# A change to a kernel

A Trainium2 kernel in Tile for eight cores. Each change is traced through the code before it is run; then its result is given, and at the end why.

## The inputs

From the reference program:

~~~python
kernel_name = 'mk_perceiver_d1_seqx_r4_b5f8c8'
~~~

The reference program's inputs, by name, type and shape, before any split over the cores:

~~~text
x: bfloat16 [64, 32, 256]
ctx_768: bfloat16 [64, 257, 192]
L0_xattn_Wq: bfloat16 [256, 256]
L0_xattn_bq: bfloat16 [256]
L0_xattn_Wk: bfloat16 [192, 256]
L0_xattn_bk: bfloat16 [256]
L0_xattn_Wv: bfloat16 [192, 256]
L0_xattn_bv: bfloat16 [256]
L0_xattn_Wo: bfloat16 [256, 256]
L0_xattn_bo: bfloat16 [256]
L0_attn_W: bfloat16 [256, 256]
L0_attn_proj: bfloat16 [256]
L0_attn_concat_w: bfloat16 [256, 512]
L0_attn_concat_b: bfloat16 [256]
L0_ffn_Wg: bfloat16 [8, 256]
L0_ffn_W1: bfloat16 [8, 1024, 256]
L0_ffn_b1: bfloat16 [8, 1024]
L0_ffn_Wo: bfloat16 [256, 512]
L0_ffn_bo: bfloat16 [256]
~~~

## The kernel

This version passes the check below.

~~~python
import ml_dtypes
import numpy as np
import concourse.bass as bass
import concourse.tile as tile
from concourse import mybir
F32 = mybir.dt.float32
BF = mybir.dt.bfloat16
U32 = mybir.dt.uint32
I32 = mybir.dt.int32
AF = mybir.ActivationFunctionType
OP = mybir.AluOpType
EN = mybir.EngineType
GROUPS = [list(range(8))]
NEG = -1e30
def input_shard_spec():
    ax = ("core_a", "core_b", "hbm")
    return {
        "x": (ax, None, None),
        "ctx_768": (ax, None, None),
        "L0_ffn_W1": (ax, None, None),
        "L0_ffn_b1": (ax, None),
        "L0_ffn_Wo": (ax, None),
        "L0_attn_concat_w": (ax, None),
    }
def _table():
    b = np.zeros((128, 408), np.float32)
    p = np.arange(128)
    def tt(i):
        return 8 * ((i // 8) % 8) + 2 * ((i % 8) // 2) + i // 64
    b[:, 0:128] = np.eye(128)
    b[:, 128:136] = np.where(p[:, None] // 16 == np.arange(8)[None, :], 0.25, 0.0)
    pn = ((p % 32) // 2) * 8 + (p // 32) * 2 + p % 2
    b[p, 136 + pn] = 1.0
    t, al = tt(p), p % 2
    b[:, 264:392] = np.where((t[None, :] < t[:, None]) & (al[None, :] == al[:, None]), 0.0, NEG)
    b[:, 392:396] = np.where((p[:, None] // 16) % 4 == np.arange(4)[None, :], 0.25, 0.0)
    b[:, 396:404] = np.arange(8)[None, :]
    b[:, 404] = -0.5
    b[:, 405] = 1.0
    b[:, 406] = t >= 2
    b[:, 407] = t < 2
    return b.astype(ml_dtypes.bfloat16)
def kernel(tc, ins, outs):
    nc = tc.nc
    x, ctxd = ins["x"], ins["ctx_768"]
    out = outs[0]
    V, S, T, P, SY = nc.vector, nc.scalar, nc.tensor, nc.gpsimd, nc.sync
    btd = nc.inline_tensor(_table(), name="btab")
    with tc.sbuf_pool(name="sb", bufs=1) as sb, tc.sbuf_pool(name="wk", bufs=3) as wk:
        def bank(pool, tag, bufs, dt):
            return pool.tile([128, 512 if dt == F32 else 1024], dt, tag=tag, name=tag, bufs=bufs)
        zf = sb.tile([128, 512], BF, name="zf")
        V.memset(zf[:], 0.0)
        pp1 = tc.psum_pool(name="ps1", bufs=1)
        pp = pp1.__enter__()
        def tp():
            return bank(pp, "D", 3, BF)
        def mm():
            return bank(pp, "D", 3, F32)
        def act():
            return bank(pp, "A", 4, F32)
        fillers = [pp]
        def keep_busy(n, cols=128):
            t = bank(fillers[0], "fill", 1, F32)
            for _ in range(n):
                T.matmul(t[:, 0:cols], zf[:, 0:128], zf[:, 0:cols], start=True, stop=True)
        with tc.manual_schedule(engines={EN.Activation, EN.SP}):
            warm = sb.tile([1, 8], F32, name="warm")
            V.memset(warm[:], 0.0)
            xn = sb.tile([128, 2, 256], BF, name="xn")
            for h in range(2):
                (SY, S)[h].dma_start(out=xn[:, h], in_=x[:, :, :].rearrange("(b s) q c -> s b q c", s=2)[h])
            idb = sb.tile([128, 408], BF, name="idb")
            SY.dma_start(out=idb[:], in_=btd[:, :])
            ident = idb[:, 0:128]
            ind8 = idb[:, 128:136]
            perm = idb[:, 136:264]
            cmask = idb[:, 264:392]
            onec = idb[:, 405:406]
            rows = sb.tile([4, 128], BF, name="rows")
            rows2 = sb.tile([4, 128], BF, name="rows2")
            ctx = sb.tile([128, 8, 384], BF, name="ctx")
            def load_ctx(h):
                SY.dma_start(out=ctx[:, 4 * h:4 * h + 4],
                             in_=ctxd[:, 0:256, :].rearrange("(b s) (p k) c -> s p b (k c)", k=2, s=2)[h])
            wq = sb.tile([128, 2, 256], BF, name="wq")
            S.dma_start(out=wq[:], in_=ins["L0_xattn_Wq"][:, :].rearrange("(k p) n -> p k n", p=128))
            for i, nm in enumerate(("L0_xattn_bq", "L0_xattn_bk")):
                S.dma_start(out=rows[2 * i:2 * i + 2, :], in_=ins[nm][:].rearrange("(a b) -> a b", b=128))
            load_ctx(0)
            wkv1 = sb.tile([128, 2, 2, 256], BF, name="wkv1")
            wkv2 = sb.tile([128, 2, 256], BF, name="wkv2")
            def load_kv(i, nm):
                w = ins[nm][:, :]
                S.dma_start(out=wkv1[:, i], in_=bass.AP(w.tensor, w.offset, [[256, 128], [64 * 256, 2], [1, 256]]))
            load_kv(0, "L0_xattn_Wk")
            ctail = sb.tile([8, 192], BF, name="ctail")
            w1n = sb.tile([128, 2, 4, 256], BF, name="w1n")
            SY.dma_start(out=w1n[:], in_=ins["L0_ffn_W1"][0, :, :].rearrange("(a p h) d -> p a h d", a=2, h=4))
            load_kv(1, "L0_xattn_Wv")
            b1n = sb.tile([128, 2, 4], BF, name="b1n")
            wos = sb.tile([32, 512], BF, name="wos")
            S.dma_start(out=wos[:], in_=ins["L0_ffn_Wo"][:, :])
            cws = sb.tile([32, 512], BF, name="cws")
            S.dma_start(out=cws[:], in_=ins["L0_attn_concat_w"][:, :])
            S.activation(warm[:], warm[:], AF.Exp)
            load_ctx(1)
            wg = sb.tile([8, 256], BF, name="wg")
            def late_loads():
                P.dma_start(out=b1n[:], in_=ins["L0_ffn_b1"][0, :].rearrange("(a p h) -> p a h", a=2, h=4))
                P.dma_start(out=ctail[:], in_=ctxd[:, 256, :])
                for i, nm in enumerate(("L0_xattn_bv", "L0_attn_proj")):
                    P.dma_start(out=rows2[2 * i:2 * i + 2, :], in_=ins[nm][:].rearrange("(a b) -> a b", b=128))
                P.dma_start(out=wg[:], in_=ins["L0_ffn_Wg"][:, :])
            wox = sb.tile([128, 2, 256], BF, name="wox")
            SY.dma_start(out=wox[:], in_=ins["L0_xattn_Wo"][:, :].rearrange("(k p) n -> p k n", p=128))
            brow = sb.tile([128, 3, 256], BF, name="brow")
            wat = sb.tile([128, 2, 256], BF, name="wat")
            def load_brow(i, nm):
                SY.dma_start(out=brow[:, i], in_=ins[nm][:].rearrange("(o n) -> o n", o=1).to_broadcast([128, 256]))
            load_brow(0, "L0_xattn_bo")
            SY.dma_start(out=wat[:], in_=ins["L0_attn_W"][:, :].rearrange("(k p) n -> p k n", p=128))
            load_brow(1, "L0_ffn_bo")
            load_brow(2, "L0_attn_concat_b")
        ft = sb.tile([128, 16], F32, name="ft")
        iota8 = ft[:, 4:12]
        mhalf = sb.tile([128, 1], F32, name="mhalf")
        V.memset(mhalf[:], -0.5)
        def layernorm(src, dst, n):
            st = wk.tile([128, 2, 6], F32, name="st")
            mv = [wk.tile([128, 2], F32, name=f"mv_{i}") for i in range(n)]
            rs = [wk.tile([128, 1], F32, name=f"rs_{i}") for i in range(n)]
            for i in range(n):
                V.bn_stats(st[:, i], src[:, i])
                V.bn_aggr(mv[i][:], st[:, i])
                V.tensor_scalar(mv[i][:, 1:2], mv[i][:, 1:2], 1e-5, None, OP.add)
                P.tensor_tensor(rs[i][:], mv[i][:, 1:2], mhalf[:], OP.pow)
            for i in range(n):
                V.tensor_scalar(dst[:, i], src[:, i], mv[i][:, 0:1], rs[i][:], OP.subtract, OP.mult)
        cols = sb.tile([128, 8], F32, name="cols")
        xl = sb.tile([128, 2, 256], BF, name="xl")
        xlT = sb.tile([128, 2, 256], BF, name="xlT")
        qT = sb.tile([128, 2, 256], BF, name="qT")
        qbd = sb.tile([128, 2, 4, 256], BF, name="qbd")
        def query_norm():
            layernorm(xn, xl, 2)
            V.tensor_copy(ft[:], idb[:, 392:408])
        def query_flip():
            t = tp()
            for s in range(2):
                for k in range(2):
                    T.transpose(t[:, k * 256 + s * 128:k * 256 + s * 128 + 128], xl[:, s, k * 128:k * 128 + 128], ident)
            V.tensor_copy(xlT[:].rearrange("p a b -> p (a b)"), t[:, 0:512])
        qm = []
        def query_proj():
            m = mm()
            qm.append(m)
            for f in range(2):
                for k in range(2):
                    T.matmul(m[:, f * 256:f * 256 + 256], wq[:, k, f * 128:f * 128 + 128], xlT[:, k, :], start=(k == 0), stop=(k == 1))
        def query_store():
            for f in range(2):
                S.activation(qT[:, f], qm[0][:, f * 256:f * 256 + 256], AF.Identity, bias=cols[:, f:f + 1])
        def spread(i):
            V.tensor_copy(wkv2[0:64, i], wkv1[64:128, i, 1])
            V.tensor_copy(wkv2[64:128, i], wkv1[0:64, i, 0])
        def query_blocks():
            for h in range(4):
                V.tensor_scalar(qbd[:, :, h, :], qT[:], ft[:, h:h + 1], None, OP.mult)
        cT1 = sb.tile([128, 2, 8, 128], BF, name="cT1")
        cT2 = sb.tile([128, 8, 128], BF, name="cT2")
        kT = sb.tile([128, 2, 2, 8, 128], BF, name="kT")
        vv = sb.tile([128, 8, 2, 16, 17], BF, name="vv")
        pT = sb.tile([128, 8, 2, 2, 2, 4, 32], BF, name="pT")
        rall = sb.tile([128, 2, 256], BF, name="rall")
        ys = [sb.tile([128, 256], BF, name=f"ys{s}") for s in range(2)]
        def keys(s):
            b0 = 4 * s
            t = tp()
            for k in range(2):
                for b in range(4):
                    T.transpose(t[:, k * 512 + b * 128:k * 512 + b * 128 + 128], ctx[:, b0 + b, k * 256:k * 256 + 128], ident)
            V.tensor_copy(cT1[:, :, b0:b0 + 4, :], t[:].rearrange("p (k b n) -> p k b n", k=2, b=4))
        def keys_mid(s):
            b0 = 4 * s
            t = tp()
            for b in range(4):
                T.transpose(t[:, b * 128:b * 128 + 128], ctx[:, b0 + b, 128:256], ident)
            if s == 0:
                T.transpose(t[:, 512:516], rows[:, :], ident[0:4, 0:4])
                V.tensor_copy(cols[:, 0:4], t[:, 512:516])
                V.tensor_copy(cT2[:, b0:b0 + 4, :], t[:, 0:512].rearrange("p (b n) -> p b n", b=4))
            else:
                V.tensor_copy(cT2[:, b0:b0 + 4, :], t[:, 0:512].rearrange("p (b n) -> p b n", b=4))
        def key_proj(s, f, engs):
            b0 = 4 * s
            ms = [act(), act()]
            for i in range(2):
                for k in range(2):
                    if i == f:
                        T.matmul(ms[k][:], wkv1[:, 0, k, f * 128:f * 128 + 128], cT1[:, k, b0:b0 + 4, :], start=(i == 0), stop=(i == 1))
                    else:
                        T.matmul(ms[k][:], wkv2[64 * k:64 * k + 64, 0, f * 128:f * 128 + 128], cT2[64 * k:64 * k + 64, b0:b0 + 4, :],
                                 start=(i == 0), stop=(i == 1))
            for k in range(2):
                dst, src, bias = kT[:, f, k, b0:b0 + 4, :], ms[k][:].rearrange("p (b n) -> p b n", b=4), cols[:, 2 + f:3 + f]
                if engs[k] is S:
                    S.activation(dst, src, AF.Identity, bias=bias)
                else:
                    V.tensor_scalar(dst, src, bias, None, OP.add)
        def scores(b):
            sc = [act(), act()]
            for k in range(2):
                for f in range(2):
                    for g in range(2):
                        T.matmul(sc[g][:, (2 * k + f) * 128:(2 * k + f) * 128 + 128],
                                 kT[64 * g:64 * g + 64, f, k, b, :],
                                 qbd[64 * g:64 * g + 64, f, :, b * 32:b * 32 + 32], start=True, stop=True)
            for g in range(2):
                S.activation(pT[:, b, g].rearrange("p b c d e -> p (b c d e)"), sc[g][:], AF.Exp)
        def values(b, between=None):
            ms = [mm(), mm()]
            for j in range(2):
                for i in range(2):
                    for k in range(2):
                        o = ms[k][:, j * 256:j * 256 + 256]
                        if i == j:
                            T.matmul(o, cT1[:, k, b + j, :], wkv1[:, 1, k, :], start=(i == 0), stop=(i == 1))
                        else:
                            T.matmul(o, cT2[64 * k:64 * k + 64, b + j, :], wkv2[64 * k:64 * k + 64, 1, :], start=(i == 0), stop=(i == 1))
                if j == 0 and between is not None:
                    scores(between)
            for k in range(2):
                V.tensor_copy(vv[:, b:b + 2, k, :, 0:16], ms[k][:].rearrange("p (b h d) -> p b h d", b=2, h=16))
        oo = [sb.tile([128, 16, 16], BF, name=f"oo{s}") for s in range(2)]
        otl = [sb.tile([128, 16, 17], BF, name=f"otl{s}") for s in range(2)]
        okf = [sb.tile([128, 16], F32, name=f"okf{s}") for s in range(2)]
        oks = [sb.tile([128, 16], F32, name=f"oks{s}") for s in range(2)]
        okc = [sb.tile([128, 1], F32, name=f"okc{s}") for s in range(2)]
        okb = sb.tile([128, 2], BF, name="okb")
        oki = sb.tile([1, 1], I32, name="oki")
        def check():
            m = mm()
            for s in range(2):
                T.matmul(m[0:1, 0:1], okb[:, s:s + 1], onec, start=(s == 0), stop=(s == 1))
            V.tensor_copy(oki[:], m[0:1, 0:1])
        def tail_values(s):
            b0 = 4 * s
            mt = mm()
            T.matmul(mt[:, 0:256], ct1[:, b0:b0 + 4, :], wkv1[:, 1, 0, :], start=True, stop=False)
            T.matmul(mt[:, 0:256], ct2[:, b0:b0 + 4, :], wkv2[0:64, 1, :], start=False, stop=True)
            V.tensor_copy(vtl[:, s], mt[:, 0:256].rearrange("p (h d) -> p h d", h=16))
        vtl = sb.tile([128, 2, 16, 16], F32, name="vtl")
        def tail_weigh(s):
            P.tensor_tensor(otl[s][:, :, 0:16], vtl[:, s], ptl[:, s].unsqueeze(2).to_broadcast([128, 16, 16]), OP.mult)
            P.tensor_copy(otl[s][:, :, 16], ptl[:, s])
        def attend(s):
            b0 = 4 * s
            mo = mm()
            for b in range(4):
                T.matmul(mo[32 * b:32 * b + 32, 0:272], ident[:, 32 * b:32 * b + 32], otl[s][:].rearrange("p h d -> p (h d)"),
                         start=True, stop=False, tile_position=(0, 32 * b))
            for h in range(16):
                f, g, hh = h // 8, (h // 4) % 2, h % 4
                for k in range(2):
                    for b in range(4):
                        T.matmul(mo[32 * b:32 * b + 32, h * 17:h * 17 + 17], pT[:, b0 + b, g, k, f, hh, :], vv[:, b0 + b, k, h, :],
                                 start=False, stop=(h == 15 and k == 1), tile_position=(0, 32 * b))
            mo3 = mo[:, 0:272].rearrange("p (h d) -> p h d", h=16)
            rden = wk.tile([128, 16], F32, name="rden")
            V.reciprocal(rden[:], mo3[:, :, 16])
            V.tensor_scalar(okf[s][:], mo3[:, :, 16], 1e-20, None, OP.is_ge)
            V.scalar_tensor_tensor(oks[s][:], mo3[:, :, 16], 1e30, okf[s][:], OP.is_le, OP.mult, accum_out=okc[s][:])
            V.tensor_tensor(oo[s][:], mo3[:, :, 0:16], rden[:].unsqueeze(2).to_broadcast([128, 16, 16]), OP.mult)
            V.tensor_copy(okb[:, s:s + 1], okc[s][:])
        oTs = [sb.tile([128, 2, 16, 4, 2], BF, name=f"oT{s}") for s in range(2)]
        def project(s):
            t = tp()
            for f in range(2):
                T.transpose(t[:, f * 128:f * 128 + 128], oo[s][:, 8 * f:8 * f + 8, :], ident)
            oT = oTs[s]
            for f in range(2):
                V.tensor_scalar(oT[:, f], t[:, f * 128:f * 128 + 128].rearrange("p (b s a) -> p s b a", b=4, a=2), cols[:, 4 + f:5 + f], None, OP.add)
        def project_out(s):
            oT = oTs[s]
            my = mm()
            for f in range(2):
                T.matmul(my[:, 0:256], oT[:, f], wox[:, f, :], start=(f == 0), stop=False)
            T.matmul(my[:, 0:256], perm, xn[:, s], start=False, stop=True)
            V.tensor_tensor(ys[s][:], my[:, 0:256], brow[:, 0, :], OP.add)
        pack = sb.tile([128, 2304], BF, name="pack")
        w1m = sb.tile([128, 2, 4, 256], BF, name="w1m")
        wall = sb.tile([128, 8, 2304], BF, name="wall")
        def w1_shift():
            for a in range(2):
                for h in range(4):
                    eng = P if a == 1 and h > 1 else V
                    eng.tensor_scalar(w1m[:, a, h], w1n[:, a, h], w1n[:, a, h, 255:256], None, OP.subtract)
            P.tensor_copy(w1m[:, :, :, 255], b1n[:])
        def w1_flip(k):
            t = tp()
            for a in range(2):
                for h in range(4):
                    T.transpose(t[:, a * 512 + h * 128:a * 512 + h * 128 + 128], w1m[:, a, h, k * 128:k * 128 + 128], ident)
            V.tensor_copy(pack[:, k * 1024:k * 1024 + 1024], t[:])
        def small_flip():
            t = tp()
            for c in range(4):
                T.transpose(t[:, c * 32:c * 32 + 32], cws[:, c * 128:c * 128 + 128], ident[0:32, 0:32])
            for h in range(4):
                T.transpose(t[:, 128 + h * 32:160 + h * 32], wos[:].rearrange("d (p h) -> d h p", h=4)[:, h, :], ident[0:32, 0:32])
            V.tensor_copy(pack[:, 2048:2304], t[:, 0:256])
        def send_weights():
            with tc.collective(replica_groups=GROUPS, shared_outs=[wall[:]], sems=1, stream="w") as cc:
                cc.remote_dma_broadcast_einops(wall[:], pack[:], remote_sem=cc.sems[0], repeat="R p f -> S p R f")
                cc.wait_inc(cc.sems[0], 16, acquire=[wall[:]])
        ct1 = sb.tile([128, 8, 32], BF, name="ct1")
        ct2 = sb.tile([64, 8, 32], BF, name="ct2")
        ktl = sb.tile([128, 2, 8], BF, name="ktl")
        prod = sb.tile([128, 2, 8, 32], BF, name="prod")
        ptl = sb.tile([128, 2, 16], F32, name="ptl")
        cts = sb.tile([128, 2, 8], BF, name="cts")
        def tail_flip():
            t2 = tp()
            T.transpose(t2[:, 0:8], ctail[:, 0:128], ident[0:8, 0:8])
            T.transpose(t2[0:64, 8:16], ctail[:, 128:192], ident[0:8, 0:8])
            V.tensor_copy(cts[:, 0], t2[:, 0:8])
            V.tensor_copy(cts[0:64, 1], t2[0:64, 8:16])
            for dst, src in ((ct1[:], cts[:, 0]), (ct2[:], cts[0:64, 1])):
                n = dst.shape[0]
                P.tensor_copy(dst.rearrange("p (s b) q -> p s b q", s=2),
                              src.rearrange("p (b s) -> p s b", s=2).unsqueeze(3).to_broadcast([n, 2, 4, 32]))
        def tail_keys():
            m = mm()
            for f in range(2):
                T.matmul(m[:, f * 8:f * 8 + 8], wkv1[:, 0, 0, f * 128:f * 128 + 128], cts[:, 0], start=True, stop=False)
                T.matmul(m[:, f * 8:f * 8 + 8], wkv2[0:64, 0, f * 128:f * 128 + 128], cts[0:64, 1], start=False, stop=True)
            for f in range(2):
                V.tensor_scalar(ktl[:, f], m[:, f * 8:f * 8 + 8].rearrange("p (b s) -> p s b", s=2), cols[:, 2 + f:3 + f], None, OP.add)
            for f in range(2):
                P.tensor_tensor(prod[:, f], qT[:, f].rearrange("p (b q) -> p b q", q=32),
                                ktl[:, f].unsqueeze(2).to_broadcast([128, 8, 32]), OP.mult)
        def tail_scores():
            m = mm()
            for s in range(2):
                for f in range(2):
                    T.matmul(m[:, s * 16 + f * 8:s * 16 + f * 8 + 8], prod[:, f, 4 * s:4 * s + 4, :], ind8, start=True, stop=True)
            S.activation(ptl[:].rearrange("p s h -> p (s h)"), m[:, 0:32], AF.Exp)
        prep = sb.tile([128, 2, 128], BF, name="prep")
        wgm = sb.tile([8, 256], BF, name="wgm")
        wgT = sb.tile([128, 2, 8], BF, name="wgT")
        def gate_shift():
            V.tensor_scalar(wgm[:], wg[:], wg[:, 255:256], None, OP.subtract)
            V.memset(wgm[:, 255:256], 0.0)
        def small_prep():
            t = tp()
            T.transpose(t[:, 16:20], rows2[:, :], ident[0:4, 0:4])
            for k in range(2):
                T.transpose(t[:, k * 8:k * 8 + 8], wgm[:, k * 128:k * 128 + 128], ident[0:8, 0:8])
            V.tensor_copy(cols[:, 4:8], t[:, 16:20])
            V.tensor_copy(wgT[:].rearrange("p a b -> p (a b)"), t[:, 0:16])
            V.tensor_copy(prep[:], cols[:, 6:8].unsqueeze(2).to_broadcast([128, 2, 128]))
        with tc.manual_schedule(engines={EN.PE, EN.DVE, EN.Activation, EN.Pool}):
            keep_busy(10, 512)
            query_norm()
            late_loads()
            P.memset(vv[:, :, :, :, 16:17], 1.0)
            query_flip()
            spread(0)
            keys(0)
            query_proj()
            keys_mid(0)
            query_store()
            key_proj(0, 0, (S, V))
            query_blocks()
            key_proj(0, 1, (S, S))
            keys(1)
            scores(0)
            spread(1)
            w1_shift()
            keys_mid(1)
            w1_flip(0)
            scores(1)
            w1_flip(1)
            small_flip()
            tail_flip()
            send_weights()
            values(0)
            key_proj(1, 0, (V, V))
            scores(2)
            gate_shift()
            key_proj(1, 1, (V, S))
            scores(3)
            tail_keys()
            values(2, 4)
            tail_scores()
            tail_values(0)
            tail_weigh(0)
            values(4, 5)
            attend(0)
            scores(6)
            tail_values(1)
            tail_weigh(1)
            values(6, 7)
            small_prep()
            project(0)
            attend(1)
            project_out(0)
            project(1)
            check()
            project_out(1)
        good = nc.values_load(oki[0:1, 0:1], min_val=0, max_val=4096)
        with tc.If(good < 4096, preferred_fallthrough_block=False):
            for b in range(8):
                s, bl = b // 4, b % 4
                for f in range(2):
                    for g in range(2):
                        r = slice(64 * g, 64 * g + 64)
                        qc = wk.tile([128, 4, 32], BF, name="qc")
                        V.tensor_copy(qc[r], qbd[r, f, :, b * 32:b * 32 + 32])
                        sc = act()
                        for k in range(2):
                            T.matmul(sc[:, k * 128:k * 128 + 128], qc[r].rearrange("p a b -> p (a b)"), kT[r, f, k, b, :], start=True, stop=True)
                        T.matmul(sc[:, 256:257], qc[r].rearrange("p a b -> p (a b)"), ktl[r, f, b:b + 1], start=True, stop=True)
                        sl = wk.tile([128, 257], F32, name="sl")
                        V.tensor_scalar(sl[:], sc[:, 0:257], 10000.0, -10000.0, OP.min, OP.max)
                        nm = wk.tile([128, 1], F32, name="nmx")
                        V.tensor_reduce(nm[:], sl[:], mybir.AxisListType.X, OP.max, negate=True)
                        pe = wk.tile([128, 257], BF, name="pe")
                        S.activation(pe[:], sl[:], AF.Exp, bias=nm[:])
                        t = tp()
                        for k in range(2):
                            T.transpose(t[:, k * 128:k * 128 + 128], pe[:, k * 128:k * 128 + 128], ident)
                            V.tensor_copy(pT[:, b, g, k, f].rearrange("p a b -> p (a b)"), t[:, k * 128:k * 128 + 128])
                        for hh in range(4):
                            h = f * 8 + g * 4 + hh
                            V.tensor_copy(ptl[32 * bl:32 * bl + 32, s, h:h + 1], pe[32 * hh:32 * hh + 32, 256:257])
            for s in range(2):
                tail_weigh(s)
                attend(s)
                project(s)
                project_out(s)
        with tc.collective(replica_groups=GROUPS, shared_outs=[rall[:]], sems=1) as cc:
            for s in range(2):
                cc.remote_dma_broadcast_einops(rall[64 * s:64 * s + 64], ys[s][:], remote_sem=cc.sems[0],
                                               rearrange="R (S t q) c -> S (R q) t c", sizes={"t": 2})
            cc.wait_inc(cc.sems[0], 32, acquire=[rall[:]])
        pp1.__exit__(None, None, None)
        pp2 = tc.psum_pool(name="ps2", bufs=1)
        pq = pp2.__enter__()
        fillers[0] = pq
        def chain_bank(s, dt=F32):
            return bank(pq, f"c{s}", 1, dt)
        def ring():
            return bank(pq, "A", 5, F32)
        def normalise(src, dst):
            st = wk.tile([128, 6], F32, name="st1")
            mv = wk.tile([128, 2], F32, name="mv1")
            rs = wk.tile([128, 1], F32, name="rs1")
            V.bn_stats(st[:], src)
            V.bn_aggr(mv[:], st[:])
            V.tensor_scalar(mv[:, 1:2], mv[:, 1:2], 1e-5, None, OP.add)
            P.tensor_tensor(rs[:], mv[:, 1:2], mhalf[:], OP.pow)
            yield
            V.tensor_scalar(dst, src, mv[:, 0:1], rs[:], OP.subtract, OP.mult)
        def flip_rows(s, src, dst, on_act=False):
            t = chain_bank(s, BF)
            for k in range(2):
                T.transpose(t[:, k * 128:k * 128 + 128], src[:, k * 128:k * 128 + 128], ident)
            if on_act:
                S.activation(dst[:].rearrange("p a b -> p (a b)"), t[:, 0:256], AF.Copy)
            else:
                V.tensor_copy(dst[:].rearrange("p a b -> p (a b)"), t[:, 0:256])
        def over_time(s, res):
            xa = sb.tile([128, 256], BF, name=f"xa{s}")
            yield from normalise(rall[:, s], xa[:])
            yield
            xaT = sb.tile([128, 2, 128], BF, name=f"xaT{s}")
            flip_rows(s, xa, xaT)
            r2 = sb.tile([128, 256], F32, name=f"r2{s}")
            P.tensor_scalar(r2[:], xa[:], ft[:, 15:16], None, OP.mult)
            P.tensor_tensor(r2[:], r2[:], rall[:, s], OP.add)
            yield
            m = chain_bank(s)
            for f in range(2):
                for k in range(2):
                    T.matmul(m[:, f * 128:f * 128 + 128], wat[:, k, f * 128:f * 128 + 128], xaT[:, k, :], start=(k == 0), stop=(k == 1))
            hp = sb.tile([128, 2, 128], BF, name=f"hp{s}")
            S.activation(hp[:].rearrange("p a b -> p (a b)"), m[:, 0:256], AF.Tanh)
            yield
            yv = sb.tile([128, 256], BF, name=f"yv{s}")
            my = ring()
            om = ring()
            def context_values():
                for k in range(2):
                    T.matmul(my[:, 0:256], xaT[:, k, :], wall[:, :, 2112 + k * 32:2144 + k * 32], start=(k == 0), stop=(k == 1))
                S.activation(yv[:], my[:, 0:256], AF.Copy)
            def own_part():
                T.matmul(om[:, 0:256], ident, brow[:, 2, :], start=True, stop=False)
                for k in range(2):
                    T.matmul(om[:, 0:256], xaT[:, k, :], wall[:, :, 2048 + k * 32:2080 + k * 32], start=False, stop=False)
            m = chain_bank(s)
            T.matmul(m[:, 0:128], ident, cmask, start=True, stop=False)
            for k in range(2):
                T.matmul(m[:, 0:128], prep[:, k, :], hp[:, k, :], start=False, stop=(k == 1))
            mx = sb.tile([128, 1], F32, name=f"mx{s}")
            V.tensor_reduce(mx[:], m[:, 0:128], mybir.AxisListType.X, OP.max, negate=True)
            at = sb.tile([128, 128], BF, name=f"at{s}")
            rsum = sb.tile([128, 1], F32, name=f"rsum{s}")
            S.activation(at[:], m[:, 0:128], AF.Exp, bias=mx[:], accum_out=rsum[:])
            yield
            if s == 0:
                context_values()
                own_part()
            yield
            V.reciprocal(rsum[:], rsum[:])
            an = sb.tile([128, 128], BF, name=f"an{s}")
            V.tensor_scalar(an[:], at[:], rsum[:], None, OP.mult)
            yield
            if s:
                context_values()
                own_part()
            t = chain_bank(s, BF)
            T.transpose(t[:, 0:128], an[:], ident)
            aT = sb.tile([128, 128], BF, name=f"aT{s}")
            V.tensor_copy(aT[:], t[:, 0:128])
            yield
            T.matmul(om[:, 0:256], aT[:], yv[:], start=False, stop=True)
            x3 = sb.tile([128, 256], F32, name=f"x3{s}")
            ot = sb.tile([128, 256], F32, name=f"ot{s}")
            S.activation(ot[:], om[:, 0:256], AF.Tanh, scale=ft[:, 14:15])
            if s:
                S.activation(warm[:], warm[:], AF.Sigmoid)
            yield
            V.tensor_tensor(x3[:], ot[:], r2[:], OP.add)
            yield
            xf = sb.tile([128, 256], BF, name=f"xf{s}")
            yield from normalise(x3[:], xf[:])
            V.memset(xf[:, 255:256], 1.0)
            yield
            xfT = sb.tile([128, 2, 128], BF, name=f"xfT{s}")
            flip_rows(s, xf, xfT, on_act=(s == 0))
            x3b = sb.tile([128, 256], F32, name=f"x3b{s}")
            P.tensor_tensor(x3b[:], x3[:], brow[:, 1, :], OP.add)
            yield
            m = chain_bank(s)
            for k in range(2):
                T.matmul(m[:, 0:8], xfT[:, k, :], wgT[:, k, :], start=(k == 0), stop=(k == 1))
            res[s] = (xfT, x3b, None)
            yield
            m8 = sb.tile([128, 8], F32, name=f"m8{s}")
            i8 = sb.tile([128, 8], U32, name=f"i8{s}")
            V.max(m8[:], m[:, 0:8])
            ge = sb.tile([128, 8], F32, name=f"ge{s}")
            zz = sb.tile([128, 1], F32, name=f"zz{s}")
            i2 = sb.tile([128, 2], F32, name=f"i2{s}")
            first = sb.tile([128, 8], F32, name=f"first{s}")
            second = sb.tile([128, 8], F32, name=f"second{s}")
            nm = sb.tile([128, 1], F32, name=f"nm{s}")
            V.tensor_scalar(nm[:], m8[:, 0:1], -1.0, None, OP.mult)
            up = sb.tile([128, 8], F32, name=f"up{s}")
            dn = sb.tile([128, 8], F32, name=f"dn{s}")
            S.activation(up[:], m8[:], AF.Sigmoid, bias=nm[:])
            S.activation(dn[:], m8[:], AF.Sigmoid, bias=m8[:, 0:1], scale=-1.0)
            V.max_index(i8[:], m8[:], m[:, 0:8])
            V.tensor_copy(i2[:], i8[:, 0:2])
            V.tensor_scalar(first[:], iota8, i2[:, 0:1], None, OP.is_equal)
            V.tensor_scalar(second[:], iota8, i2[:, 1:2], None, OP.is_equal)
            yield
            V.reciprocal(dn[:], dn[:])
            V.scalar_tensor_tensor(ge[:], up[:], 1.0, dn[:], OP.mult, OP.mult, accum_out=zz[:])
            s12 = sb.tile([128, 1], F32, name=f"s12{s}")
            V.scalar_tensor_tensor(s12[:], zz[:], 1e-9, ge[:, 0:1], OP.mult, OP.add)
            V.tensor_tensor(s12[:], s12[:], ge[:, 1:2], OP.add)
            V.scalar_tensor_tensor(second[:], second[:], ge[:, 1:2], first[:], OP.mult, OP.add)
            V.reciprocal(s12[:], s12[:])
            cb = sb.tile([128, 8], F32, name=f"comb{s}")
            V.tensor_scalar(cb[:], second[:], s12[:], None, OP.mult)
            res[s] = (xfT, x3b, cb)
        queue = []
        held = [[], []]
        def expert_mm(s, e):
            xfT = res[s][0]
            ab = [ring(), ring()]
            for h in (1, 0):
                for k in range(2):
                    T.matmul(ab[1 - h][:], xfT[:, k, :], wall[:, e, k * 1024 + h * 512:k * 1024 + h * 512 + 512],
                             start=(k == 0), stop=(k == 1))
            queue.append((s, e, ab))
        def expert_gate():
            s, e, ab = queue.pop(0)
            sg = wk.tile([128, 512], BF, name="sg")
            S.activation(sg[:], ab[0][:], AF.Sigmoid)
            gg = wk.tile([128, 512], BF, name="gg", bufs=8)
            V.scalar_tensor_tensor(gg[:], ab[1][:], res[s][2][:, e:e + 1], sg[:], OP.mult, OP.mult)
            return s, e, gg
        def add(eng, p, q):
            d = wk.tile([128, 512], BF, name="sum", bufs=6)
            eng.tensor_tensor(d[:], p[:], q[:], OP.add)
            return d
        def total(s, e, gg):
            h = held[s]
            h.append(gg)
            if e % 2 and (s == 0 or e < 4):
                h[-2:] = [add(P, h[-2], h[-1])]
            elif e == 5:
                h[-2:] = [add(V, h[-2], h[-1])]
            if e == 3 and s == 0:
                h[-2:] = [add(P, h[-2], h[-1])]
            elif e == 6 and s == 0:
                h[:2] = [add(V, h[0], h[1])]
        gats = [sb.tile([64, 8, 2, 256], BF, name=f"gat{s}") for s in range(2)]
        yos = [sb.tile([128, 256], BF, name=f"yo{s}") for s in range(2)]
        def finish_flip(s):
            gT = sb.tile([128, 4, 128], BF, name=f"gT{s}")
            if s == 0:
                t = chain_bank(s, BF)
                for h in range(4):
                    T.transpose(t[:, h * 128:h * 128 + 128], held[s][0][:, h * 128:h * 128 + 128], ident)
                V.tensor_copy(gT[:].rearrange("p a b -> p (a b)"), t[:, 0:512])
            else:
                ts = [chain_bank(0), chain_bank(1)]
                for t in ts:
                    T.matmul(t[:, 0:256], zf[:, 0:128], zf[:, 0:256], start=True, stop=False)
                for i, h in [(i, h) for i in range(4) for h in range(4)]:
                    T.matmul(ts[h // 2][:, (h % 2) * 128:(h % 2) * 128 + 128], held[s][i][:, h * 128:h * 128 + 128], ident,
                             start=False, stop=(i == 3 and h % 2 == 1))
                S.activation(gT[:, 0:2].rearrange("p a b -> p (a b)"), ts[0][:, 0:256], AF.Copy)
                V.tensor_copy(gT[:, 2:4].rearrange("p a b -> p (a b)"), ts[1][:, 0:256])
            return gT
        def finish_proj(s, gT):
            ms = [chain_bank(0)] if s == 0 else [ring(), ring()]
            n = 256 // len(ms)
            for hs in ((0, 1), (2, 3)):
                for i, m in enumerate(ms):
                    for h in hs:
                        w = wall[:, i * n // 32:(i + 1) * n // 32, 2176 + h * 32:2208 + h * 32]
                        T.matmul(m[:, 0:n], gT[:, h], w, start=(h == 0), stop=(h == 3))
            return ms
        def finish_sum(s, ms):
            n = 256 // len(ms)
            for i, m in enumerate(ms):
                V.tensor_tensor(yos[s][:, i * n:i * n + n], m[:, 0:n], res[s][1][:, i * n:i * n + n], OP.add)
        def give(s):
            n = 4 if s else 2
            w = 64 // n
            parts = [gats[s][w * i:w * i + w] for i in range(n)]
            dst = out[:, :, :].rearrange("(q u) (j v a) c -> u v q j (a c)", u=2, v=2, a=2)
            with tc.collective(replica_groups=GROUPS, shared_outs=parts, sems=n) as cc:
                for i in range(n):
                    cc.remote_dma_broadcast_einops(parts[i], yos[s][2 * w * i:2 * w * i + 2 * w], remote_sem=cc.sems[i],
                                                   repeat="R (t a) f -> S t R a f", sizes={"a": 2})
                for i in range(n):
                    cc.wait_inc(cc.sems[i], 16, acquire=[parts[i]])
            for i in range(n):
                eng = SY if s == 0 or i % 2 == 0 else S
                q = w * i % 32
                eng.dma_start(out=dst[w * i // 32, s][q:q + w], in_=parts[i].rearrange("q j a c -> q j (a c)"))
        with tc.manual_schedule(engines={EN.PE, EN.DVE, EN.Activation, EN.Pool}):
            res = [None, None]
            gens = [over_time(0, res), over_time(1, res)]
            def advance(steps):
                for i in steps:
                    next(gens[int(i)], None)
            advance("0101010101" "01" "0100" "11")
            keep_busy(8, 512)
            advance("0010" "1" "000")
            expert_mm(0, 0)
            advance("0")
            late = None
            order = [(s, e) for s in range(2) for e in range(8)]
            for i, (s, e) in enumerate(order):
                if i + 1 < len(order):
                    expert_mm(*order[i + 1])
                if i == 10:
                    held[0][:] = [add(V, *held[0])]
                if i == 11:
                    gT = finish_flip(0)
                if i == 12:
                    m0 = finish_proj(0, gT)
                done = expert_gate()
                if late:
                    total(*late)
                late = done
                if i in (0, 2, 3, 4, 5):
                    advance("1")
                if i == 12:
                    finish_sum(0, m0)
                    give(0)
                    held[1][:2] = [add(P, *held[1][:2])]
            total(*late)
            gT = finish_flip(1)
            m1 = finish_proj(1, gT)
            finish_sum(1, m1)
            give(1)
        pp2.__exit__(None, None, None)
~~~

## The check

Each version is built for the chip and then run in the instruction-level simulator with its race detector on. The run must end, and the outputs must be finite and agree with the reference within bounds. A version can fail by a data race, a semaphore race, a deadlock, NaN or inf, wrong values, a read of memory that it has not written, or a refusal by the build. The simulator fills memory that was never written with NaN and refuses most reads of bytes that still belong to an earlier tile. Tile gives a tile its slot at its first write; tiles of one tag take their slots in the order in which the code first writes them, while other ready work may be reordered; a deadlock over slots is found when the kernel is built. The race detector takes semaphore waits and drains, with what follows from them, as order. Queue order serves between TensorE's matmuls and transposes, except in the row-tile case below; on another engine it does not order a compute instruction's write after an earlier compute instruction's read, whatever the distance. It also counts as data races, when nothing orders them, two engines on one PSUM bank and 32-partition quadrant, reads included; two matmuls from different row tiles of one tiling mode into one bank and quadrant; and two Pool instructions in which different Q7 cores both read or both write the same 16 partitions, the cores being counted from each operand's start partition. A wait on an engine's compute instruction covers its earlier compute instructions. Most reads of SBUF or PSUM bytes last written under another tensor's name are refused, padding included.

## Change 1, to the kernel above

~~~diff
--- before.py
+++ after.py
@@ -374,33 +374,32 @@
             key_proj(0, 0, (S, V))
             query_blocks()
             key_proj(0, 1, (S, S))
+            spread(1)
             keys(1)
             scores(0)
-            spread(1)
+            keys_mid(1)
             w1_shift()
-            keys_mid(1)
+            values(0, 1)
+            key_proj(1, 0, (S, S))
             w1_flip(0)
-            scores(1)
+            scores(2)
             w1_flip(1)
             small_flip()
             tail_flip()
             send_weights()
-            values(0)
-            key_proj(1, 0, (V, V))
-            scores(2)
             gate_shift()
-            key_proj(1, 1, (V, S))
-            scores(3)
+            key_proj(1, 1, (S, S))
             tail_keys()
-            values(2, 4)
+            values(2, 3)
             tail_scores()
             tail_values(0)
             tail_weigh(0)
-            values(4, 5)
+            values(4, 4)
             attend(0)
-            scores(6)
+            scores(5)
             tail_values(1)
             tail_weigh(1)
+            scores(6)
             values(6, 7)
             small_prep()
             project(0)
~~~

### Trace

1. The diff, hunk by hunk; it has one hunk, and it only touches the call list of the first compute `manual_schedule`.
 - `spread(1)` moves ahead of `keys(1)`: DVE, `wkv1[:, 1]` to `wkv2[:, 1]`.
 - `keys_mid(1)` moves ahead of `w1_shift()`: one "D" bank, `cT2[:, 4:8]`.
 - `values(0)` becomes `values(0, 1)`, placed before `w1_flip(0)`; it absorbs `scores(1)`: two "D" and two "A" banks.
 - `key_proj(1, 0, ...)` moves up, and both `key_proj(1, ·)` calls use engines `(S, S)` instead of `(V, V)` and `(V, S)`.
 - `scores(2)` moves between the two `w1_flip` calls; `values(2, 4)` becomes `values(2, 3)`; `values(4, 5)` becomes `values(4, 4)`; `scores(5)` follows `attend(0)`; `scores(6)` follows `tail_weigh(1)`.

2. Is every score block still produced once and before its reader? The new order is `scores(0)`, 1 (inside `values(0, 1)`), 2, 3 (inside `values(2, 3)`), 4 (inside `values(4, 4)`), 5, 6, 7 (inside `values(6, 7)`). All eight `pT[:, b]` are written. `attend(0)` reads `pT[:, b0 + b, ...]` for 0..3; the last of these is written in `values(2, 3)`, three calls earlier. `attend(1)` reads 4..7, and 7 is traced in `values(6, 7)` before it. The second argument of `values(4, 4)` is a batch index for `scores`, so the repeated 4 means values 4 and 5 with scores 4. No block is left out or doubled.

3. Does each `scores(b)` read written keys? It reads `kT[64 * g:64 * g + 64, f, k, b, :]` for both f. Blocks 0..3 come from `key_proj(0, 0)` and `key_proj(0, 1)`, both ahead of `scores(0)`. Block 4 is first read in `values(4, 4)`, after `key_proj(1, 0)` and `key_proj(1, 1)`. `scores(2)` sits between these two calls but reads block 2 only. Within the data flow, the PE read follows an ACT write of `kT`, which Tile tracks across engines. Closed.

4. Are the operands of the moved `values(0, 1)` and `key_proj(1, 0)` present? `values(0, 1)` uses `cT1[:, k, 0..1]` from `keys(0)`, `cT2[..., 0..1]` from `keys_mid(0)`, `wkv1[:, 1]` from the DMA `load_kv(1, "L0_xattn_Wv")`, and `wkv2[..., 1, :]` from `spread(1)`, now earlier still. `key_proj(1, 0)` reads `cT1[:, k, 4:8]` from `keys(1)` and `cT2[..., 4:8]` from `keys_mid(1)`, which precedes it. Its bias `cols[:, 2:3]` was written in `keys_mid(0)`. `values(4, 4)` reads blocks 4 and 5 from the same two writers. Nothing is read unwritten.

5. Can the "A" tag, four banks, deadlock? The first writes are in this order: `key_proj(0,0)` takes slots 0, 1; `key_proj(0,1)` takes 2, 3; `scores(0)` 0, 1; `scores(1)` 2, 3; `key_proj(1,0)` 0, 1; `scores(2)` 2, 3; `key_proj(1,1)` 0, 1; `scores(3)` 2, 3; then 4, 5, 6, 7 in turn. Each pair needs the evacuation of the pair two places before it. For `scores(1)` that is the two `S.activation` calls of `key_proj(0, 1)`; for `key_proj(1, 0)` it is the Exp pair of `scores(0)`; for `scores(2)` it is the Exp pair of `scores(1)`. ACT runs these in the same code order and none waits for a later PE instruction. No cycle forms.

6. Can the "D" tag, three banks, deadlock, since `values(0, 1)` holds two while `scores(1)` runs? `scores(1)` takes only "A" banks and its evacuation is on ACT, so it needs no "D" slot. Sequence: `keys(1)`, `keys_mid(1)`, the two of `values(0, 1)`, `w1_flip(0)`, `w1_flip(1)`, `small_flip`, and so on. The second tile of `values(0, 1)` needs the bank of `keys(1)`, whose copy precedes `w1_shift()` on DVE. `w1_flip(0)` needs the bank of `keys_mid(1)`, also copied earlier. `w1_flip(1)` needs the first `values` bank, whose `V.tensor_copy(vv[...])` is traced before the copy of `w1_flip(0)`. Later, `values(4, 4)` takes two and `attend(0)` one; `tail_values(1)` needs a bank whose `vv` copy precedes `attend(0)`'s DVE work. Every release precedes its claim in code order on all engines.

7. Does DVE order close a loop through `w1_shift()`? It waits for the `w1n` DMA and, via `P.tensor_copy(w1m[:, :, :, 255], b1n[:])`, Pool waits for DVE writes and the `b1n` load. DVE does not wait for Pool there. The PE transposes of `w1_flip` wait for both, and the work now ahead of them depends on neither. Pool's own order stays `w1_shift`, `tail_flip`, `send_weights`, `tail_keys`, `tail_weigh(0)`, `tail_weigh(1)`, so its neighbour pairs are unchanged and the collective keeps its place relative to the `pack` writes.

8. Do moved matmuls bring different row tiles into one bank? In `scores`, `sc[g]` only receives operands from partitions `64 * g`, so each bank has one row tile. In `values`, `ms[k]` receives full 128-row matmuls and 64-row matmuls at `64 * k` only. `key_proj` has the same form. Between `j == 0` and `j == 1`, `scores` writes other banks. When a bank passes from row tile 1 in `key_proj` to row tile 0 in `scores`, PE waits for the evacuating reader, which itself waited for the earlier matmuls. No conflict.

9. Is accumulation disturbed by the interposed `scores`? In `ms[k]`, the j=0 group ends with `stop=(i == 1)` before `scores`; j=1 opens with `start=True` on columns 256:512. By the Trainium skill's PSUM page, `first_mm` clears bits over the bank but not data, so the finished columns 0:256 survive. All 512 columns are written before the copy.

10. Is the ACT form of `key_proj(1, ·)` legal and numerically the same? `S.activation(dst, src, AF.Identity, bias=bias)` reads fp32 PSUM, takes a [128, 1] fp32 bias and writes bf16 SBUF, with src and dst both [128, 4, 128]. The DVE branch adds the same column. The ScalarE page says computation is fp32 internally, and names identity's budget as 1 ULP, far below bf16 rounding. One engine now evacuates both banks.

11. Does any same-engine write follow an earlier read without a wait? ACT now writes `kT[:, f, k, 4:8]`, which nothing reads earlier. `spread(1)` writes `wkv2[:, 1]` for the first time. `small_prep` writes `cols[:, 4:8]`, disjoint from the 2:4 bias columns. The moved `scores(5)` and `scores(6)` write fresh `pT` blocks. No new overwrite hazard exists.

12. Does the tail path still hold? `tail_keys` writes `ktl` and `prod`; `tail_scores` writes `ptl`; `tail_weigh(0)` fills `otl[0]` before `attend(0)`. `tail_weigh(1)` precedes `attend(1)`. `scores(6)` between them touches none of these. The fallback `tc.If` reads `qbd`, `kT`, and `ktl`, all complete.

13. Weighing: the riskiest new access is the `scores(1)` claim of "A" banks while `values(0, 1)` holds two "D" banks. It closes on `S.activation(pT[:, b, g]...)` and the ACT evacuations of `key_proj(0, 1)`, which precede it and need no "D" slot. No fault was found in ordering, slots, operands or numbers; the forecast is a pass.

Verdict before the run: it passes the check (chance of passing: 94 in 100).

### Result

The version passed the check.

## Why change 1 passed

A near version read memory that it had not written, or went out of bounds:

~~~text
concourse.bass_interp.WorkerFailure: Worker process crashed during simulation: 1 (exit code 1), 2 (exit code 1), 3 (exit code 1), 4 (exit code 1), 5 (exit code 1), 6 (exit code 1), 7 (exit code 1), 8 (exit code 1)
Worker 1 raised RuntimeError: Attempt to read data for sbuf tensor pT_158 (id: 36) accessed memory that's uninitialized
(The other workers' errors are in this exception's `raised`, and on stderr.)
~~~

From that version to this one:

~~~diff
--- before.py
+++ after.py
@@ -395,9 +395,10 @@
             tail_values(0)
             tail_weigh(0)
-            values(4, 5)
+            values(4, 4)
             attend(0)
-            scores(6)
+            scores(5)
             tail_values(1)
             tail_weigh(1)
+            scores(6)
             values(6, 7)
             small_prep()
~~~

The change hands the score blocks out anew: `values(0, 1)`, `scores(2)`, `values(2, 3)`, `values(4, 4)`, `scores(5)`, `scores(6)` and `values(6, 7)`. With the opening `scores(0)`, each `pT[:, b]` for b = 0 to 7 is written once. The break that the near version makes is to lose one block while renumbering.

The line that prevents it is `values(4, 4)`: its second argument runs `scores(between)`, and it is the only call that produces block 4, because the earlier `values(2, 4)` has become `values(2, 3)`.

The near version keeps `values(4, 5)` there and then calls `scores(6)`. Its blocks are 0, 1, 2, 3, 5, 6 and 7, with no 4. `attend(1)` has b0 = 4 and reads `pT[:, b0 + b, g, k, f, hh, :]` for b = 0 to 3, so it reads block 4. The message names `pT_158` as uninitialized; it gives no block or instruction, but `attend` is the only code that reads `pT` and block 4 is the only block without a writer, so `attend(1)` at block 4 is the reader.

The rule comes from the check and the message: a matmul's read of bytes never written is refused. In the passing version `scores(5)` and `scores(6)` also stand before `attend(1)`, and `scores(4)` follows both `key_proj(1, ...)` calls, so its keys exist.

On a chip. No chip run of this version is shown, and a pass in the simulator leaves that open.

The trace in hindsight. The forecast was right. Step 2 decided it: it listed all eight blocks with their producers and readers, and saw that the second argument of `values(4, 4)` is a score index.

Step 2 is false in one count: "three calls earlier". From `values(2, 3)` come `tail_scores()`, `tail_values(0)`, `tail_weigh(0)`, `values(4, 4)` and then `attend(0)`, so it is five calls earlier; the order it argues from still holds. Step 3 is false where it has the PE read of `kT` follow an ACT write in every case: `key_proj(0, 0, (S, V))` has DVE write the k = 1 half of f = 0 for blocks 0 to 3. Tile tracks that write too, so the conclusion stands.

Step 13 named the bank claims of `scores(1)` as riskiest, while the near run shows a dropped score block failing. The pass settles the slot doubts of steps 5 and 6 for this build, and the ACT evacuation of step 10 within the check's bounds.

To carry over. When a change renumbers calls that each fill one block of a shared tile, list every block index against its one producer and its reader; a second argument such as the one in `values(4, 4)` may be the only producer.
